# A change to a kernel

A Trainium2 kernel in raw Bass. Each change is traced through the code before it is run; then its result is given, and at the end why.

## The inputs

From the reference program:

~~~python
kernel_name = 'mk_gnn_ffn_d2_gnn_r8_e9f0b8'
~~~

The reference program's inputs, by name, type and shape:

~~~text
x: float32 [6250, 256]
src: int32 [100000]
dst: int32 [100000]
edge_weight: float32 [100000]
L0_gnn_W1: float32 [256, 256]
L0_gnn_al1: float32 [2, 128]
L0_gnn_ar1: float32 [2, 128]
L0_gnn_b1: float32 [2, 128]
L0_gnn_W2: float32 [256, 256]
L0_gnn_al2: float32 [1, 256]
L0_gnn_ar2: float32 [1, 256]
L0_gnn_b2: float32 [1, 256]
L0_ffn_Wg: float32 [256, 8]
L0_ffn_bg: float32 [8]
L0_ffn_W1: float32 [8, 256, 512]
L0_ffn_b1: float32 [8, 512]
L0_ffn_W2: float32 [8, 512, 256]
L0_ffn_b2: float32 [8, 256]
L1_gnn_W1: float32 [256, 256]
L1_gnn_b1: float32 [256]
L1_gnn_W2: float32 [256, 256]
L1_gnn_b2: float32 [256]
L1_gnn_gamma: float32 [256]
L1_gnn_beta: float32 [256]
L1_ffn_Wr: float32 [256, 8]
L1_ffn_br: float32 [8]
L1_ffn_W1: float32 [8, 256, 512]
L1_ffn_b1: float32 [8, 512]
L1_ffn_W2: float32 [8, 512, 256]
L1_ffn_b2: float32 [8, 256]
L1_ffn_gamma: float32 [256]
L1_ffn_beta: float32 [256]
~~~

## The kernel

This version passes the check below. Parts that the changes do not touch are left out, as marked.

~~~python
import concourse.bass as bass
from concourse import mybir
from contextlib import ExitStack
F32 = mybir.dt.float32
BF16 = mybir.dt.bfloat16
I32 = mybir.dt.int32
I16 = mybir.dt.int16
ALU = mybir.AluOpType
ACT = mybir.ActivationFunctionType
AX = mybir.AxisListType
N, D, E = 6250, 256, 100000
HALVES = D // 128
TILE, GROUP_TILES, WIN = 128, 8, 80
GE = TILE * GROUP_TILES
GROUPS = -(-E // GE)
EP = GROUPS * GE
TILES = EP // TILE
NT, CT = 112, 4
CH = NT * CT
CHUNKS = -(-N // CH)
NP = CHUNKS * CH
NA = NP + WIN
PAD_DST = N
UNROLL = 8
PAIR_TILES = 2 * GROUP_TILES
MAX_STEPS = GROUPS + -(-NP // WIN)
LOOPS = (GROUPS - 2) // UNROLL
LONG_LOOPS = -(-(MAX_STEPS - 2) // UNROLL)
# ... lines 29 to 41 left out
BIG = 1.0e30
EXPERTS, HID = 8, 512
HC = HID // 128
# ... lines 45 to 55 stand in the diff
        self.nc, self.name, self.ctx, self.sems = nc, name, ExitStack(), []
    def __enter__(self):
        return self
# ... lines 59 to 64 left out
    def sb(self, name, shape, dt=F32):
        return self.ctx.enter_context(self.nc.sbuf_tensor(f"{self.name}_{name}", shape, dt))
    def ps(self, name, shape, dt=F32):
        return self.ctx.enter_context(self.nc.psum_tensor(f"{self.name}_ps_{name}", shape, dt))
    def sem(self, name):
        self.sems.append(self.nc.alloc_semaphore(f"{self.name}_s_{name}"))
        return self.sems[-1]
    def block(self):
        return self.ctx.enter_context(self.nc.Block())
def make_identity(nc, pool, ident, sem):
    pool.memset(ident[:, :], 0.0).then_inc(sem, 1)
    pool.wait_ge(sem, 1)
    pool.affine_select(out=ident[:, :], in_=ident[:, :], compare_op=ALU.not_equal, fill=1.0, base=0,
                       pattern=[[-1, 128]], channel_multiplier=1).then_inc(sem, 1)
def plan_steps(nc, io, keep, dram):
    with Phase(nc, "plan") as ph:
        per = GROUP_TILES
# ... lines 82 to 87 left out
        last = ph.sb("last", [128, GROUPS], I32)
# ... lines 89 to 120 left out
        loaded, cols_in, iotas, made, stored, tabs, nils, agg_clear = (
            ph.sem(n) for n in ("loaded", "cols_in", "iotas", "made", "stored", "tabs", "nils", "agg_clear"))
        idsem = ph.sem("idsem")
        block = ph.block()
# ... lines 125 to 151 left out
        def _(act):
            act.wait_ge(nils, 1)
            pieces = [(r, min(r + 1280, NODE_ROWS)) for r in range(0, NODE_ROWS, 1280)]
            for lo, hi in pieces:
                act.dma_start(dram["agg"][lo:hi, :].rearrange("(p r) w -> p (r w)", p=128),
                              nil[:, 0:(hi - lo) // 128 * AGG_W]).then_inc(agg_clear, 16)
            for t, w in ((dram["h2"], D + 1), (dram["x2"], D)):
                act.dma_start(t[NP:NODE_ROWS, :].rearrange("(p r) w -> p (r w)", p=128), nil[:, 0:LEAD * w]).then_inc(agg_clear, 16)
            act.wait_ge(agg_clear, 16 * (len(pieces) + 2))
# ... lines 161 to 287 left out
class SecondRows:
# ... lines 289 to 353 left out
    def turn(self, pe, v, k):
# ... lines 355 to 380 left out
    def scale(self, dve, v, k, turn):
        dve.wait_ge(self.agg_in[k], turn * 16 + 16)
        heads_of = self.a[k][:, :].rearrange("p (h w) -> p h w", w=HEAD_W)
        dve.tensor_scalar(self.inv[:, :], heads_of[:, :, HEAD_W - 1], 1e-30, None, ALU.max)
        dve.drain()
        dve.reciprocal(self.inv[:, :], self.inv[:, :])
        dve.drain()
        dve.wait_ge(self.turned2, v + 1)
        for hf in range(HALVES):
            dve.tensor_scalar(self.h[k][:, hf * 128:(hf + 1) * 128], heads_of[:, hf, 0:128], self.inv[:, hf:hf + 1], None, ALU.mult)
        dve.drain().then_inc(self.h_ready2, 1)
    def split(self, dve, v, k):
# ... lines 393 to 405 left out
def edge_walk(nc, keep, dram, name, table, heads, nodes=None):
    H, gat = max(heads, 1), heads > 0
    HW = D // H + 1
    HS = HW + 2 if gat else HW
# ... lines 410 to 414 left out
    with Phase(nc, name) as ph:
        Z = [ph.sb(f"rows{k}", [128, PT, RW]) for k in range(UNROLL // 2)]
        idx = [ph.sb(f"idx{k}", [128, GROUP_TILES], I32) for k in range(UNROLL)]
# ... lines 418 to 421 left out
        S = [ph.sb(f"whot{k}", [128, H, GROUP_TILES, WIN]) for k in range(HOTS)]
# ... lines 423 to 428 left out
        if gat:
# ... lines 430 to 456 left out
            X, L = ph.sb("x", [128, 2, H, CT1]), ph.sb("l", [128, 2, H, CT1])
            LOADS = 16 * (2 + 2 + 2 + 2)
            inputs = [ph.sem(f"inputs{k}") for k in range(INS)]
            (cols4, el_turned, ends_ready, ends_turned, ins_ready, ins_turned, max_ready, x_ready, w_ready,
             sp_tick, row_tick) = (ph.sem(n) for n in (
                 "cols4", "el_turned", "ends_ready", "ends_turned", "ins_ready", "ins_turned", "max_ready",
                 "x_ready", "w_ready", "sp_tick", "row_tick"))
        gathered = [ph.sem(f"gathered{k}") for k in range(UNROLL)]
# ... lines 465 to 472 stand in the diff
        AHEAD = 2
        def row_of(eng, v):
            return eng.value_load(keep["seqtab"][0:1, bass.ds(v, 1)], min_val=0, max_val=NODE_ROWS - TILE)
        def pairs_left(eng):
            return eng.value_load(keep["tail"][0:1, 1:2], min_val=LEAST_TAIL // 2, max_val=NODE_TILES // 2)
        def turns(eng):
            return eng.value_load(keep["n0tab"][0:1, STEP_TAB:STEP_TAB + 1], min_val=LOOPS, max_val=LONG_LOOPS)
# ... lines 480 to 483 left out
        if gat:
            @block.sync
            def _(sp):
                def load(p, q):
                    sp.wait_ge(cols4, p + 1)
                    sp.sem_inc(sp_tick, 1)
                    for j in range(2):
# ... lines 491 to 494 left out
                        sp.dma_start(erw[q][:, j, :], er_rows[bass.ds(n0, WIN), :]).then_inc(inputs[q], 16)
                        sp.dma_start(R[q][j * GROUP_TILES * H:(j + 1) * GROUP_TILES * H, :],
                                     dram[f"reset{H}"][bass.ds(g * (GROUP_TILES * H), GROUP_TILES * H), :]) \
                          .then_inc(inputs[q], 16)
# ... lines 499 to 512 stand in the diff
                if node:
                    node.start_sp(sp)
# ... lines 515 to 523 left out
                if node:
# ... lines 525 to 528 left out
                    with sp.Fori(0, left) as i:
# ... lines 530 to 532 left out
                        node.store(sp, i * 2 + (u + 1), 0, row_of(sp, i * 2 + (u + 1)))
                    node.store(sp, left * 2 + u, 1, row_of(sp, left * 2 + u))
                    node.finish_sp(sp, [left + (n * (PAIRS // 2) + 1)] * 2)
# ... lines 536 to 548 stand in the diff
                pool.sem_inc(pool_tick, 1)
                for t in range(GROUP_TILES):
                    pool.indirect_dma_start(
                        out=Z[k // 2][:, k % 2 * GROUP_TILES + t, :], out_offset=None, in_=table,
                        in_offset=bass.IndirectOffsetOnAxis(ap=idx[k][:, t:t + 1], axis=0)).then_inc(gathered[k], 16)
# ... lines 554 to 560 left out
        def _(act):
            def copy_idx(s, k):
                g = group(act, s)
                act.activation(idx[k][:, :], keep["src"][:, bass.ds(g * GROUP_TILES, GROUP_TILES)],
                               ACT.Copy).then_inc(idx_ready, 1)
# ... lines 566 to 573 left out
            def exps(p, q):
# ... lines 575 to 577 left out
                act.activation(W[q][:, :, :], Dd[:, :, :], ACT.Exp, scale=-1.0).then_inc(w_ready, 1)
                act.wait_ge(w_ready, p + 1)
                act.sem_inc(act_tick, 1)
            def scale(s, k, w):
                act.wait_ge(hot0_ready, s + 1)
                act.wait_ge(done8, s + (UNROLL + 1 - HOTS))
                for t in range(GROUP_TILES):
                    col = k % 2 * GROUP_TILES + t
                    last = act.activation(S[k % HOTS][:, H - 1, t, :], S0[k % HOTS][:, t, :], ACT.Copy,
                                          scale=w[:, H - 1, col:col + 1] if gat else weight[k][:, t:t + 1])
                last.then_inc(scaled_ready, 1)
            def window(s, k, started):
# ... lines 590 to 593 left out
                act.activation(wsb[k % 2][:, :], P[k % 2][0:WIN, 0:AW], ACT.Copy).then_inc(win_ready2, 1)
                act.wait_ge(win_ready2, s + 3)
                act.dma_start(agg[bass.ds(n0, WIN), 0:AW], wsb[k % 2][:, :]).then_inc(stored, 16)
# ... lines 597 to 599 left out
            act.wait_ge(consts, 1)
# ... lines 601 to 883 left out
def layer_norm_stats(dve, x, stats, mv):
    for t in range(CT):
        dve.bn_stats(stats[:, t, :], x[:, t, :])
    dve.drain()
    for t in range(CT):
        dve.bn_aggr(mv[:, t, :], stats[:, t, :])
    dve.drain()
    dve.tensor_scalar(mv[:, :, 1:2], mv[:, :, 1:2], LN_EPS, None, ALU.add)
def normalise(dve, out, x, mv, rstd):
    dve.reciprocal(rstd[:, :], mv[:, :, 1])
    dve.drain()
    for t in range(CT):
        dve.tensor_scalar(out[:, t, :], x[:, t, :], mv[:, t, 0:1], rstd[:, t:t + 1], ALU.subtract, ALU.mult)
# ... lines 897 to 908 left out
def chunk_rows(ap, c):
    return ap[bass.ds(c * CH, CH), :].rearrange("(t p) w -> p t w", p=NT)
def attention_rows(nc, io, keep, dram):
    H = 2
    HW = D // H + 1
    HS, AW = HW + 2, D + 2 * H
# ... lines 915 to 929 left out
        stats = ph.sb("stats", [NT, CT, 6])
        mv = ph.sb("mv", [NT, CT, 2])
        rstd = ph.sb("rstd", [NT, CT])
# ... lines 933 to 937 left out
        w_in, augmented, var_ready, std_ready, h_used2, tr_ready = (sems[n] for n in (
            "w_in", "augmented", "var_ready", "std_ready", "h_used2", "tr_ready"))
        tr_used1, hT_ready, z_tiles8, z_copied4, er_done = (sems[n] for n in (
            "tr_used1", "hT_ready", "z_tiles8", "z_copied4", "er_done"))
        h_ready, ones_set, stored2, zeros, tick, ptick = (sems[n] for n in (
            "h_ready", "ones_set", "stored2", "zeros", "tick", "ptick"))
        x_in, store = (sems["x_in0"], sems["x_in1"]), (sems["store0"], sems["store1"])
        block = ph.block()
        TURNS = CHUNKS // 2
# ... lines 947 to 1058 left out
def after_attention(nc, io, keep, dram):
    ident = keep["ident"]
    with Phase(nc, "post") as ph:
# ... lines 1062 to 1065 left out
        before = ph.sb("before", [NT, EXPERTS, EXPERTS])
# ... lines 1067 to 1069 left out
        x1 = [ph.sb(f"x1{k}", [NT, CT, D]) for k in range(2)]
        h = [ph.sb(f"h{k}", [NT, CT, D]) for k in range(2)]
        stats, mv, rstd = ph.sb("stats", [NT, CT, 6]), ph.sb("mv", [NT, CT, 2]), ph.sb("rstd", [NT, CT])
# ... lines 1073 to 1083 left out
        x_in, agg_in, store = (x_in0, x_in1), (agg_in0, agg_in1), (store0, store1)
        block = ph.block()
        TURNS = CHUNKS // 2
# ... lines 1087 to 1115 left out
        def _(act):
            act.wait_ge(w_in, 64)
            def std(c, k, used):
                act.wait_ge(var_ready, c + 1)
                act.activation(mv[:, :, 1:2], mv[:, :, 1:2], ACT.Sqrt).then_inc(std_ready, 1)
                act.wait_ge(tr_ready, c + 1)
                for hf in range(HALVES):
                    last = act.activation(hT[:, hf, :], psT[hf][:, 0:CH], ACT.Copy)
                last.then_inc(hT_ready, 1)
            pipeline(act, (std, 1))
        @block.tensor
        def _(pe):
            pe.wait_ge(w_in, 64)
            def gate(c, k, used):
                pe.wait_ge(hT_ready, c + 1)
# ... lines 1131 to 1140 left out
        def _(dve):
            dve.wait_ge(w_in, 64)
            def residual(c, k, used):
                dve.wait_ge(agg_in[k], used * 16 + 16)
# ... lines 1145 to 1149 left out
                dve.wait_ge(stored2, c + 1)
# ... lines 1151 to 1156 left out
                dve.drain().then_inc(var_ready, 1)
                dve.wait_ge(std_ready, c + 1)
# ... lines 1159 to 1181 left out
def dispatch(nc, io, keep, dram):
    TT = CHUNKS * CT
    with Phase(nc, "disp") as ph:
# ... lines 1185 to 1187 left out
        within = ph.sb("within", [NT, TT, EXPERTS])
        tot = ph.sb("tot", [NT, EXPERTS, TT])
        run = ph.sb("run", [NT, EXPERTS, TT])
        flat1 = ph.sb("flat1", [NT, EXPERTS * TT])
        cnt, cnti = ph.sb("cnt", [NT, EXPERTS]), ph.sb("cnti", [NT, EXPERTS], I32)
        blk, blki = ph.sb("blk", [NT, EXPERTS]), ph.sb("blki", [NT, EXPERTS], I32)
# ... lines 1194 to 1220 stand in the diff
            sp.dma_start(keep["blktab"][:, 0:MAX_BLOCKS], dram["blk"]).then_inc(tab, 16)
            sp.wait_ge(tab, 32)
# ... lines 1223 to 1250 stand in the diff
            pe.wait_ge(iot, 2)
# ... lines 1252 to 1257 stand in the diff
            dve.memset(flat1[:, :], 1.0)
# ... lines 1259 to 1264 stand in the diff
            dve.drain()
            dve.tensor_tensor_scan(run[:, :, :].rearrange("p e t -> p (e t)"), flat1[:, :],
                                   tot[:, :, :].rearrange("p e t -> p (e t)"), 0.0, ALU.mult, ALU.add)
# ... lines 1268 to 1292 left out
            dve.tensor_copy(keep["blktab"][:, MAX_BLOCKS:MAX_BLOCKS + 1], nbh[:, :])
            dve.tensor_scalar(keep["blktab"][:, MAX_BLOCKS + 1:MAX_BLOCKS + 2], nbh[:, :], 1.0, None, ALU.subtract)
# ... lines 1295 to 1297 left out
            dve.tensor_scalar(hi[:, :, :], pos[:, :, :], -float(SLOTS), None, ALU.add)
            dve.drain()
# ... lines 1300 to 1317 stand in the diff
    with Phase(nc, "exp") as ph:
        W1 = [ph.sb(f"w1{k}", [128, HALVES, HID]) for k in range(2)]
# ... lines 1320 to 1324 left out
        g = [ph.sb(f"g{k}", [128, HC, BLOCK]) for k in range(2)]
        y = [ph.sb(f"y{k}", [128, BT, D]) for k in range(2)]
# ... lines 1327 to 1335 stand in the diff
        pair = ph.sem("pair")
        block = ph.block()
        LOADS = 4 * 16
        def turns(eng):
            return eng.value_load(keep["blktab"][0:1, MAX_BLOCKS:MAX_BLOCKS + 1], min_val=1, max_val=MAX_BLOCKS // 2)
        def all_but_one(eng):
            return eng.value_load(keep["blktab"][0:1, MAX_BLOCKS + 1:MAX_BLOCKS + 2], min_val=1,
                                  max_val=MAX_BLOCKS // 2 - 1)
        def ahead(eng, front, back):
            m = all_but_one(eng)
            front(0, 0, 0)
            with eng.Fori(0, m) as i:
                back(i * 2, 0, i, lambda: front(i * 2 + 1, 1, i))
                back(i * 2 + 1, 1, i, lambda: front(i * 2 + 2, 0, i + 1))
            back(m * 2, 0, m, lambda: front(m * 2 + 1, 1, m))
# ... lines 1351 to 1362 stand in the diff
                sp.sem_inc(tick, 1)
                for to, ap in ((W1, io["ffn_W1"][one, :, :].rearrange("o (k p) n -> p (o k) n", p=128)),
                               (W2, io["ffn_W2"][one, :, :].rearrange("o (k p) n -> p (o k) n", p=128)),
                               (b1, io["ffn_b1"][one, :, :].rearrange("o p k -> (o p) k")),
# ... lines 1367 to 1386 stand in the diff
                for k in range(2):
                    b = i * 2 + k
                    for hc in range(HC):
                        act.wait_ge(hid_done, b * HC + (hc + 1))
                        act.activation(g[k][:, hc, :], psH[hc % 2][:, 0:BLOCK], ACT.Gelu, bias=b1[k][:, hc:hc + 1]) \
                           .then_inc(g_ready, 1)
        @block.tensor
# ... lines 1394 to 1400 stand in the diff
                                            h[k][:, t, hf * 128:(hf + 1) * 128], ident[:, :])
                last.then_inc(tr_done, 1)
            def products(b, k, turn, next_transposes):
                def down(hc):
                    pe.wait_ge(g_ready, b * HC + (hc + 1))
# ... lines 1406 to 1409 left out
                pe.wait_ge(ins[k], turn * LOADS + LOADS)
                pe.wait_ge(hT_ready, b + 1)
                for hc in range(HC):
# ... lines 1413 to 1415 left out
                    last.then_inc(hid_done, 1)
# ... lines 1417 to 1421 left out
                down(HC - 1).then_inc(y_done, 1)
            ahead(pe, transposes, products)
# ... lines 1424 to 1439 stand in the diff
                dve.wait_ge(y_ready, b + 1)
                dve.sem_inc(psy_used2, 1)
                dve.sem_inc(block_used2, 1)
            ahead(dve, copy, rows)
def combine(nc, io, keep, dram):
    with Phase(nc, "comb") as ph:
        x1 = [ph.sb(f"x1{k}", [NT, CT, D]) for k in range(2)]
        ya = [ph.sb(f"ya{k}", [NT, 2, CT, D]) for k in range(2)]
# ... lines 1448 to 1519 stand in the diff
    ident, acc, agg, table = keep["ident"], keep["acc"], dram["agg"], dram["h2"]
    with Phase(nc, "walk3") as ph:
        Z = [ph.sb(f"rows{k}", [128, PT, HW]) for k in range(PAIRS)]
        idx = [ph.sb(f"idx{k}", [128, GROUP_TILES], I32) for k in range(UNROLL)]
# ... lines 1524 to 1526 left out
        S = [ph.sb(f"whot{k}", [128, GROUP_TILES, WIN]) for k in range(HOTS)]
# ... lines 1528 to 1532 left out
        gathered = [ph.sem(f"gathered{k}") for k in range(UNROLL)]
        (idx_ready, local_ready, hot0_ready, hot_ready, scaled_ready, done8, win_ready2, stored, consts, pool_tick,
         act_tick, pe_tick, dve_tick, sp_tick) = (ph.sem(n) for n in (
# ... lines 1536 to 1544 left out
        h2, x2, x3, h3 = ([ph.sb(f"n_{n}{k}", [TILE, D]) for k in range(2)] for n in ("h2_", "x2_", "x3_", "h3_"))
# ... lines 1546 to 1550 left out
        y_ready1, beta_rows = ph.sem("n_y_ready1"), ph.sem("n_beta_rows")
        stats = ph.sb("n_stats", [TILE, 6])
        mv1, mv2 = ph.sb("n_mv1", [TILE, 2]), [ph.sb(f"n_mv2{k}", [TILE, 2]) for k in range(2)]
        rstd, rstd3, shift = (ph.sb("n_" + n, [TILE, 1]) for n in ("rstd", "rstd3", "shift"))
        psA, psH, psRX, psT = (ph.ps("n_" + n, [128, 512]) for n in ("mean", "hid", "rows", "t"))
        psR, psX = psRX[:, 0:D], psRX[:, D:2 * D]
        agg_in, rows_in, x_landed, h_landed = ([ph.sem(f"n_{n}{k}") for k in range(2)]
                                               for n in ("agg_in", "rows_in", "x_landed", "h_landed"))
        (w_in, mean_ready2, mean_turned1, meanT_ready1, hid_done1, g_ready1, msg_done2, var1, std1, x3_ready2, var2,
         std2, norm_ready, h3_ready2, turned2, acc_done1) = (ph.sem("n_" + n) for n in (
             "w_in", "mean_ready2", "mean_turned1", "meanT_ready1", "hid_done1", "g_ready1", "msg_done2", "var1",
             "std1", "x3_ready2", "var2", "std2", "norm_ready", "h3_ready2", "turned2", "acc_done1"))
        block = ph.block()
        def row_of(eng, v):
            return eng.value_load(keep["seqtab"][0:1, bass.ds(v, 1)], min_val=0, max_val=NODE_ROWS - TILE)
        def turns(eng):
            return (eng.value_load(keep["n0tab"][0:1, STEP_TAB:STEP_TAB + 1], min_val=LOOPS, max_val=LONG_LOOPS),
                    eng.value_load(keep["n0tab"][0:1, STEP_TAB + 1:STEP_TAB + 2], min_val=LOOPS - 1,
                                   max_val=LONG_LOOPS - 1))
# ... lines 1570 to 1594 left out
        def _(sp):
# ... lines 1596 to 1605 left out
            def nodes(base, half, c, on):
                k = c % 2
                if on[0]:
                    row = bass.ds(row_of(sp, base + c), TILE)
# ... lines 1610 to 1616 left out
                if on[2]:
                    row = bass.ds(row_of(sp, base + (c - 2)), TILE)
# ... lines 1619 to 1621 left out
                if on[3]:
                    row = bass.ds(row_of(sp, base + (c - 3)), TILE)
# ... lines 1624 to 1626 left out
            def pair(base, half, c, turn, on, ahead):
# ... lines 1628 to 1642 left out
            def gather(s, k):
                pool.wait_ge(done8, s + 1)
                pool.wait_ge(idx_ready, s + 1)
                pool.sem_inc(pool_tick, 1)
                for t in range(GROUP_TILES):
                    pool.indirect_dma_start(
                        out=Z[k // 2][:, k % 2 * GROUP_TILES + t, :], out_offset=None, in_=table,
                        in_offset=bass.IndirectOffsetOnAxis(ap=idx[k][:, t:t + 1], axis=0)).then_inc(gathered[k], 16)
# ... lines 1651 to 1667 left out
            def scale(s, k):
                act.wait_ge(hot0_ready, s + 1)
                act.wait_ge(done8, s + (UNROLL + 1 - HOTS))
                for t in range(GROUP_TILES):
                    last = act.activation(S[k % HOTS][:, t, :], S0[k % HOTS][:, t, :], ACT.Copy,
                                          scale=weight[k][:, t:t + 1])
                last.then_inc(scaled_ready, 1)
# ... lines 1675 to 1929 left out
        before = ph.sb("before", [1, EXPERTS, EXPERTS])
        iot = ph.sb("iota", [1, EXPERTS])
# ... lines 1932 to 1938 left out
        ps = ph.ps("lg", [128, 512])
        w_in, mean_ready, logits, e_in, e_out, w2, bc = (ph.sem(n) for n in (
            "w_in", "mean_ready", "logits", "e_in", "e_out", "w2", "bc"))
        block = ph.block()
        @block.sync
        def _(sp):
            for t, a in ((Wr[:, :, :], io["Wr"].rearrange("(k p) n -> p k n", p=128)), (br[:, :], io["br"]),
                         (before[:, :, :], io["before"][0:1]), (iot[:, :], io["iota8"])):
                sp.dma_start(t, a).then_inc(w_in, 16)
            sp.wait_ge(w_in, 64)
        @block.tensor
        def _(pe):
            pe.wait_ge(w_in, 64)
            pe.wait_ge(mean_ready, 1)
            for hf in range(HALVES):
                last = pe.matmul(ps[0:1, 0:EXPERTS], mean[:, hf:hf + 1], Wr[:, hf, :], start=hf == 0, stop=hf == 1)
            last.then_inc(logits, 1)
            pe.wait_ge(w2, 1)
            pe.matmul(ps[:, 64:66], ones[:, :], tw[:, :], start=True, stop=True).then_inc(bc, 1)
        @block.scalar
        def _(act):
            for n in range(3):
                act.wait_ge(e_in, n + 1)
                w = EXPERTS if n < 2 else 2
                act.activation((ex if n < 2 else tw)[:, 0:w], (sc if n < 2 else tw)[:, 0:w], ACT.Exp).then_inc(e_out, 1)
# ... lines 1964 to 2022 left out
def batch_ffn(nc, io, keep, dram, out):
    acc = keep["acc"]
    FT = 4
# ... lines 2026 to 2028 left out
    with Phase(nc, "ffn") as ph:
# ... lines 2030 to 2041 left out
        stats, mv, rstd = ph.sb("stats", [128, FT, 6]), ph.sb("mv", [128, FT, 2]), ph.sb("rstd", [128, FT])
# ... lines 2043 to 2048 left out
        rows_in, store = (rows_in0, rows_in1), (store0, store1)
        block = ph.block()
# ... lines 2051 to 2120 left out
        def _(pe):
            pe.sem_inc(g_used2, 2)
            pe.wait_ge(scaled, 1)
            def up(c, u, tiles):
# ... lines 2125 to 2128 left out
                last.then_inc(hid_done, 1)
            def down(c, u, tiles):
                q, hc = divmod(u, HC)
                pe.wait_ge(g_ready, c * UNITS + (u + 1))
# ... lines 2133 to 2146 left out
        def _(dve):
# ... lines 2148 to 2156 left out
            def finish(c, k, used, tiles):
                wide = [128, tiles, D]
# ... lines 2159 to 2170 left out
                dve.drain().then_inc(var_ready, 1)
                dve.wait_ge(std_ready, c + 1)
# ... lines 2173 to 2176 left out
                dve.wait_ge(stored2, c + 1)
# ... lines 2178 to 2184 left out
def program(nc, io, out):
    def scratch(name, shape, dt=F32):
        return nc.dram_tensor(name, shape, dt).ap()
    dram = {
        "n0": scratch("step_n0", [1, STEP_TAB], I32), "g": scratch("step_group", [1, STEP_TAB], I32),
        "n0f": scratch("step_n0f", [1, STEP_TAB]), "reset1": scratch("seg_reset", [TILES, TILE + 1]), "reset2": scratch("seg_reset_twice", [2 * TILES, TILE + 1]), "rr": scratch("tile_reset", [GROUPS, 4 * GROUP_TILES]),
        "dst16": scratch("dst16", [GROUPS, GE], I16),
        "z2": scratch("z_two_heads", [NP, AGG_W + 4]), "er2": scratch("er_two_heads", [NA, 6], BF16),
# ... lines 2193 to 2199 stand in the diff
    with Phase(nc, "keep") as kp:
        keep = {
            "ident": kp.sb("ident", [128, 128]), "src": kp.sb("src", [128, TILES], I32),
            "ew": kp.sb("ew", [128, TILES]), "dst": kp.sb("dst", [128, TILES]),
            "winx": kp.sb("winx", [128, WIN]), "n0tab": kp.sb("n0tab", [1, STEP_TAB + 2], I32),
            "gtab": kp.sb("gtab", [1, STEP_TAB], I32), "minus_n0B": kp.sb("minus_n0B", [128, STEP_TAB]),
# ... lines 2206 to 2212 stand in the diff
            "rows1": lambda: attention_rows(nc, io, keep, dram),
            "walk1": lambda: edge_walk(nc, keep, dram, "walk1", dram["z2"], 2, lambda ph: SecondRows(ph, io, keep, dram)),
# ... lines 2215 to 2238 left out
    before = np.tril(np.ones((EXPERTS, EXPERTS), np.float32), -1)
# ... lines 2240 to 2274 left out
~~~

## The check

Each version is built for the chip and then run in the instruction-level simulator with its race detector on. The run must end, and the outputs must be finite and agree with the reference within bounds. A version can fail by a data race, a semaphore race, a deadlock, NaN or inf, wrong values, a read of memory that it has not written, or a refusal by the build. The simulator fills memory that was never written with NaN and refuses most reads of bytes that still belong to an earlier tile.

## Change 1, to the kernel above

~~~diff
--- before.py
+++ after.py
@@ -45,11 +45,8 @@
 LN_EPS = 1e-5
 BLOCK = 256
 MAX_BLOCKS = (2 * NP + EXPERTS * (BLOCK - 1)) // BLOCK
-LEAST_BLOCKS = 2 * NP // BLOCK
 SLOTS = MAX_BLOCKS * BLOCK
-TAIL_ROWS = (SLOTS - LEAST_BLOCKS * BLOCK) // 128
-CLEAR_ROWS = 2 * -(-SLOTS // (2 * GROUPS))
-SLOTS_CLEARED = (LONG_LOOPS * UNROLL + 6) * CLEAR_ROWS
+SLOT_COLS = SLOTS // 128
 CAPACITY = float(-(-N * 5 // (4 * EXPERTS)))
 class Phase:
     def __init__(self, nc, name):
@@ -465,8 +462,6 @@
         (idx_ready, local_ready, hot0_ready, hot_ready, scaled_ready, done8, win_ready2, stored, consts, pool_tick, act_tick, pe_tick, dve_tick) = (
             ph.sem(n) for n in ("idx_ready", "local_ready", "hot0_ready", "hot_ready", "scaled_ready", "done8", "win_ready2", "stored", "consts",
                                 "pool_tick", "act_tick", "pe_tick", "dve_tick"))
-        if name == "walk1":
-            clear, cleared, filled = ph.sb("clear", [128, TAIL_ROWS * D]), ph.sem("cleared"), ph.sem("filled")
         node = nodes(ph) if nodes else None
         block = ph.block()
         PAIRS = UNROLL // 2
@@ -499,14 +494,6 @@
                         sp.dma_start(rr[q][:, :, :, j, :],
                                      dram["rr"][one, :].rearrange("o (c h t) -> o c h t", c=2, h=2)[:, :, 0:H, :]) \
                           .then_inc(inputs[q], 16)
-                        if name == "walk1":
-                            sp.dma_start(dram["hs"][bass.ds((p * 2 + j) * CLEAR_ROWS, CLEAR_ROWS), :]
-                                         .rearrange("(p r) w -> p (r w)", r=2),
-                                         clear[0:CLEAR_ROWS // 2, 0:2 * D]).then_inc(filled, 16)
-                if name == "walk1":
-                    sp.wait_ge(cleared, 1)
-                    sp.dma_start(dram["ys"][LEAST_BLOCKS * BLOCK:SLOTS, :].rearrange("(p r) w -> p (r w)", p=128),
-                                 clear[:, 0:TAIL_ROWS * D]).then_inc(filled, 16)
                 n = turns(sp)
                 for p in range(AHEAD + 1):
                     load(p, p)
@@ -536,13 +523,8 @@
                 for p in range(AHEAD):
                     sp.wait_ge(inputs[(1 + p) % INS], n * LOADS + LOADS)
                 sp.sem_inc(sp_tick, 1)
-                if name == "walk1":
-                    sp.wait_ge(filled, n * (16 * UNROLL) + (48 + 32 * AHEAD))
-                    sp.sem_inc(sp_tick, 1)
         @block.gpsimd
         def _(pool):
-            if name == "walk1":
-                pool.memset(clear[:, :], 0.0).then_inc(cleared, 1)
             def gather(s, k):
                 pool.wait_ge(done8, s + 1)
                 pool.wait_ge(idx_ready, s + 1)
@@ -1194,27 +1176,25 @@
         upto, bend, off = (ph.sb(n, [NT, EXPERTS]) for n in ("upto", "bend", "off"))
         pos = ph.sb("pos", [NT, TT, EXPERTS])
         hi = ph.sb("hi", [NT, TT, EXPERTS])
-        slot = ph.sb("slot", [NT, 2, TT])
+        slot, sloti = ph.sb("slot", [NT, TT, 2]), ph.sb("sloti", [NT, TT, 2], I32)
+        col, coli, row = ph.sb("col", [NT, TT, 2]), ph.sb("coli", [NT, TT, 2], I32), ph.sb("row", [NT, TT, 2])
+        tok, toki = ph.sb("tok", [NT, TT, 2]), ph.sb("toki", [NT, TT, 2], I32)
+        line, linei = ph.sb("line", [NT, 128]), ph.sb("linei", [NT, 128], I32)
+        trash, trashi = ph.sb("trash", [128, 1]), ph.sb("trashi", [128, 1], I32)
+        PER = 2 * CT
+        is_row = [ph.sb(f"is_row{k}", [NT, PER, 128]) for k in range(2)]
+        is_col = [ph.sb(f"is_col{k}", [NT, PER, SLOT_COLS]) for k in range(2)]
+        who, second, pad = (ph.sb(n, [128, SLOT_COLS]) for n in ("who", "second", "pad"))
         lane, lanef = ph.sb("lane", [NT, 1], I32), ph.sb("lanef", [NT, 1])
         ecmp, ecnt, ecnti = ph.sb("ecmp", [NT, EXPERTS]), ph.sb("ecnt", [NT, 1]), ph.sb("ecnti", [NT, 1], I32)
         nbi, nbh = ph.sb("nbi", [1, 1], I32), ph.sb("nbh", [1, 1], I32)
-        rows = [ph.sb(f"rows{k}", [NT, CT, D]) for k in range(2)]
-        idx = [ph.sb(f"idx{k}", [NT, 2 * CT], I32) for k in range(2)]
-        psW, psS = ph.ps("within", [NT, 512]), ph.ps("tot", [NT, 512])
-        names = "tri_in counted slots rows_in0 rows_in1 scattered0 scattered1 idx_ready sent2 tick tab iot ptick".split()
-        (tri_in, counted, slots, rows_in0, rows_in1, scattered0, scattered1, idx_ready, sent2, tick, tab, iot,
-         ptick) = (ph.sem(n) for n in names)
-        rows_in, scattered = (rows_in0, rows_in1), (scattered0, scattered1)
+        psW, psS, psL = ph.ps("within", [NT, 512]), ph.ps("tot", [NT, 512]), ph.ps("list", [128, 512])
+        names = "tri_in counted slots made listed2 tab iot consts tick".split()
+        tri_in, counted, slots, made, listed2, tab, iot, consts, tick = (ph.sem(n) for n in names)
         block = ph.block()
-        TURNS = CHUNKS // 2
         @block.sync
         def _(sp):
             sp.dma_start(tri[:, :], io["upper"]).then_inc(tri_in, 16)
-            with sp.Fori(0, TURNS) as i:
-                for k in range(2):
-                    sp.wait_ge(sent2, i * 2 + (k + 1))
-                    sp.sem_inc(tick, 1)
-                    sp.dma_start(rows[k][:, :, :], chunk_rows(dram["h"], i * 2 + k)).then_inc(rows_in[k], 16)
             sp.wait_ge(slots, 1)
             sp.dma_start(dram["blk"].rearrange("o (p c) -> (o p) c", c=1), ecnti[0:MAX_BLOCKS, :]).then_inc(tab, 16)
             sp.wait_ge(tab, 16)
@@ -1223,28 +1203,10 @@
         @block.gpsimd
         def _(pool):
             pool.iota(lane[:, :], pattern=[[0, 1]], base=0, channel_multiplier=1).then_inc(iot, 1)
-            pool.wait_ge(slots, 1)
-            with pool.Fori(0, TURNS) as i:
-                for k in range(2):
-                    pool.wait_ge(rows_in[k], i * 16 + 16)
-                    pool.wait_ge(idx_ready, i * 2 + (k + 1))
-                    pool.sem_inc(ptick, 1)
-                    for q in range(2):
-                        for t in range(CT):
-                            pool.indirect_dma_start(
-                                out=dram["hs"], out_offset=bass.IndirectOffsetOnAxis(
-                                    ap=idx[k][:, q * CT + t:q * CT + t + 1], axis=0),
-                                in_=rows[k][:, t, :], in_offset=None, bounds_check=SLOTS - 1, oob_is_err=False) \
-                                .then_inc(scattered[k], 16)
-            for k in range(2):
-                pool.wait_ge(scattered[k], 16 * 2 * CT * TURNS)
-        @block.scalar
-        def _(act):
-            act.sem_inc(sent2, 2)
-            with act.Fori(0, TURNS) as i:
-                for k in range(2):
-                    act.wait_ge(scattered[k], i * (16 * 2 * CT) + 16 * 2 * CT)
-                    act.sem_inc(sent2, 1)
+            pool.iota(toki[:, :, :], pattern=[[NT, TT], [NP, 2]], base=1, channel_multiplier=1)
+            pool.iota(linei[:, :], pattern=[[1, 128]], base=0, channel_multiplier=0)
+            pool.iota(trashi[:, :], pattern=[[0, 1]], base=2 * NP + 1, channel_multiplier=1)
+            pool.drain().then_inc(consts, 1)
         @block.tensor
         def _(pe):
             pe.wait_ge(tri_in, 16)
@@ -1252,6 +1214,12 @@
             flat = mask[:, :, :].rearrange("p t e -> p (t e)")
             pe.matmul(psW[:, 0:TT * EXPERTS], tri[:, :], flat, start=True, stop=True)
             pe.matmul(psS[:, 0:TT * EXPERTS], ones[:, :], flat, start=True, stop=True).then_inc(counted, 1)
+            for c in range(CHUNKS):
+                pe.wait_ge(made, c + 1)
+                for u in range(PER):
+                    last = pe.matmul(psL[:, 0:SLOT_COLS], is_row[c % 2][:, u, :], is_col[c % 2][:, u, :],
+                                     start=c == 0 and u == 0, stop=c == CHUNKS - 1 and u == PER - 1)
+                last.then_inc(listed2, 1)
         @block.vector
         def _(dve):
             dve.memset(ones[:, :], 1.0)
@@ -1259,6 +1227,11 @@
             dve.drain().then_inc(iot, 1)
             dve.wait_ge(iot, 2)
             dve.tensor_copy(lanef[:, :], lane[:, :])
+            dve.wait_ge(consts, 1)
+            dve.tensor_copy(tok[:, :, :], toki[:, :, :])
+            dve.tensor_copy(line[:, :], linei[:, :])
+            dve.tensor_copy(trash[:, :], trashi[:, :])
+            dve.memset(keep["rows_of"][:, SLOT_COLS:SLOT_COLS + 4], 0.0)
             dve.wait_ge(counted, 1)
             dve.tensor_copy(tot[:, :, :], psS[:, 0:TT * EXPERTS].rearrange("p (t e) -> p e t", e=EXPERTS))
             dve.tensor_copy(within[:, :, :], psW[:, 0:TT * EXPERTS].rearrange("p (t e) -> p t e", e=EXPERTS))
@@ -1300,18 +1273,48 @@
             dve.tensor_tensor(pos[:, :, :], pos[:, :, :], mask[:, :, :], ALU.mult)
             dve.tensor_tensor(hi[:, :, :], hi[:, :, :], mask[:, :, :], ALU.mult)
             dve.drain()
-            dve.tensor_reduce(slot[:, 0, :], pos[:, :, :], axis=AX.X, op=ALU.max)
-            dve.tensor_reduce(slot[:, 1, :], hi[:, :, :], axis=AX.X, op=ALU.min)
-            dve.drain()
-            dve.tensor_scalar(slot[:, 1, :], slot[:, 1, :], float(SLOTS), None, ALU.add)
-            dve.drain()
-            dve.tensor_copy(keep["slot"][:, :, :], slot[:, :, :])
+            dve.tensor_reduce(slot[:, :, 0], pos[:, :, :], axis=AX.X, op=ALU.max)
+            dve.tensor_reduce(slot[:, :, 1], hi[:, :, :], axis=AX.X, op=ALU.min)
             dve.drain().then_inc(slots, 1)
-            with dve.Fori(0, TURNS) as i:
-                for k in range(2):
-                    dve.wait_ge(sent2, i * 2 + (k + 1))
-                    dve.tensor_copy(idx[k][:, :].rearrange("p (q t) -> p q t", q=2),
-                                    keep["slot"][:, :, bass.ds((i * 2 + k) * CT, CT)]).then_inc(idx_ready, 1)
+            dve.tensor_scalar(slot[:, :, 1], slot[:, :, 1], float(SLOTS), None, ALU.add)
+            dve.drain()
+            dve.tensor_copy(sloti[:, :, :], slot[:, :, :])
+            dve.drain()
+            dve.tensor_scalar(coli[:, :, :], sloti[:, :, :], 7, None, ALU.arith_shift_right)
+            dve.drain()
+            dve.tensor_copy(col[:, :, :], coli[:, :, :])
+            dve.drain()
+            dve.scalar_tensor_tensor(row[:, :, :], col[:, :, :], -128.0, slot[:, :, :], ALU.mult, ALU.add)
+            dve.drain()
+            for c in range(CHUNKS):
+                if c >= 2:
+                    dve.wait_ge(listed2, c - 1)
+                wide = [NT, PER, 128]
+                dve.tensor_tensor(is_row[c % 2][:, :, :], line[:, :].unsqueeze(1).to_broadcast(wide),
+                                  row[:, c * CT:(c + 1) * CT, :].rearrange("p t q -> p (t q)").unsqueeze(2).to_broadcast(wide),
+                                  ALU.is_equal)
+                for u in range(PER):
+                    t, q = c * CT + u // 2, u % 2
+                    last = dve.tensor_scalar(is_col[c % 2][:, u, :], line[:, 0:SLOT_COLS], col[:, t, q:q + 1], tok[:, t, q:q + 1],
+                                             ALU.is_equal, ALU.mult)
+                last.then_inc(made, 1)
+            dve.wait_ge(listed2, CHUNKS)
+            dve.tensor_copy(who[:, :], psL[:, 0:SLOT_COLS])
+            dve.drain()
+            dve.tensor_scalar(pad[:, :], who[:, :], 0.5, trash[:, 0:1], ALU.is_lt, ALU.mult)
+            dve.tensor_scalar(second[:, :], who[:, :], NP + 0.5, float(NP), ALU.is_gt, ALU.mult)
+            dve.tensor_scalar(who[:, :], who[:, :], 1.0, None, ALU.subtract)
+            dve.drain()
+            dve.tensor_tensor(pad[:, :], pad[:, :], who[:, :], ALU.add)
+            dve.tensor_tensor(second[:, :], who[:, :], second[:, :], ALU.subtract)
+            dve.drain()
+            dve.tensor_copy(keep["home"][:, 0:SLOT_COLS], pad[:, :])
+            for k in range(2):
+                dve.tensor_scalar(keep["home"][:, SLOT_COLS + k:SLOT_COLS + k + 1], trash[:, :], 1.0, None, ALU.subtract)
+            dve.tensor_scalar(second[:, :], second[:, :], 0.0, None, ALU.max)
+            dve.drain()
+            dve.tensor_copy(keep["rows_of"][:, 0:SLOT_COLS], second[:, :])
+            dve.drain()
 def experts(nc, io, keep, dram):
     ident = keep["ident"]
     BT = BLOCK // 128
@@ -1327,9 +1330,11 @@
         psT = ph.ps("t", [128, 512])
         psH = [ph.ps(f"hid{k}", [128, 512]) for k in range(2)]
         psY = [[ph.ps(f"y{k}{t}", [128, 512]) for t in range(BT)] for k in range(2)]
-        names = ("in0 in1 tr_done hT_ready hid_done g_ready y_done y_ready store0 store1 stored2 block_used2 "
+        idx = [ph.sb(f"idx{k}", [128, BT], I32) for k in range(2)]
+        home = [ph.sb(f"home{k}", [128, BT], I32) for k in range(2)]
+        names = ("in0 in1 tr_done hT_ready hid_done g_ready y_done y_ready store0 store1 block_used2 "
                  "psy_used2 tick").split()
-        (in0, in1, tr_done, hT_ready, hid_done, g_ready, y_done, y_ready, store0, store1, stored2, block_used2,
+        (in0, in1, tr_done, hT_ready, hid_done, g_ready, y_done, y_ready, store0, store1, block_used2,
          psy_used2, tick) = (ph.sem(n) for n in names)
         ins, store = (in0, in1), (store0, store1)
         rows_in, h_used2 = [ph.sem(f"rows_in{k}") for k in range(2)], ph.sem("h_used2")
@@ -1351,12 +1356,7 @@
             back(m * 2 + 1, 1, m, lambda: None)
         @block.sync
         def _(sp):
-            def load_rows(b, k, turn):
-                sp.wait_ge(h_used2, b + 1)
-                sp.sem_inc(tick, 1)
-                sp.dma_start(h[k][:, :, :], dram["hs"][bass.ds(b * BLOCK, BLOCK), :]
-                             .rearrange("(t p) w -> p t w", p=128)).then_inc(rows_in[k], 16)
-            def load_weights(b, k, turn, next_rows):
+            def load_weights(b, k):
                 e = sp.value_load(keep["blktab"][0:1, bass.ds(b, 1)], min_val=0, max_val=EXPERTS - 1)
                 one = bass.ds(e, 1)
                 sp.wait_ge(block_used2, b + 1)
@@ -1367,20 +1367,37 @@
                                (b2, io["ffn_b2"][one, :].to_broadcast([128, D]))):
                     t = to[k]
                     sp.dma_start(t[:, :, :] if len(t.shape) == 3 else t[:, :], ap).then_inc(ins[k], 16)
-                next_rows()
-            ahead(sp, load_rows, load_weights)
+            with sp.Fori(0, turns(sp)) as i:
+                for k in range(2):
+                    load_weights(i * 2 + k, k)
         @block.gpsimd
         def _(pool):
-            pool.sem_inc(stored2, 2)
-            with pool.Fori(0, turns(pool)) as i:
-                for k in range(2):
-                    b = i * 2 + k
-                    pool.wait_ge(y_ready, b + 1)
-                    pool.sem_inc(pair, 1)
-                    pool.dma_start(dram["ys"][bass.ds(b * BLOCK, BLOCK), :].rearrange("(t p) w -> p t w", p=128),
-                                   y[k][:, :, :]).then_inc(store[k], 16)
-                    pool.wait_ge(store[k], i * 16 + 16)
-                    pool.sem_inc(stored2, 1)
+            def gather(b, k, turn):
+                pool.wait_ge(h_used2, b + 1)
+                pool.sem_inc(pair, 1)
+                for t in range(BT):
+                    pool.indirect_dma_start(
+                        out=h[k][:, t, :], out_offset=None, in_=dram["h"],
+                        in_offset=bass.IndirectOffsetOnAxis(ap=idx[k][:, t:t + 1], axis=0)).then_inc(rows_in[k], 16)
+            def scatter(b, k, turn, next_gather):
+                next_gather()
+                pool.wait_ge(y_ready, b + 1)
+                pool.sem_inc(pair, 1)
+                for t in range(BT):
+                    pool.indirect_dma_start(
+                        out=dram["ys"], out_offset=bass.IndirectOffsetOnAxis(ap=home[k][:, t:t + 1], axis=0),
+                        in_=y[k][:, t, :], in_offset=None).then_inc(store[k], 16)
+            pool.wait_ge(h_used2, 2)
+            for k in range(2):
+                for t in range(BT):
+                    pool.indirect_dma_start(
+                        out=dram["ys"], out_offset=bass.IndirectOffsetOnAxis(ap=home[k][:, t:t + 1], axis=0),
+                        in_=y[k][:, t, :], in_offset=None).then_inc(store[k], 16)
+            ahead(pool, gather, scatter)
+            m = all_but_one(pool)
+            for k in range(2):
+                pool.wait_ge(store[k], m * (16 * BT) + 2 * 16 * BT)
+                pool.sem_inc(pair, 1)
         @block.scalar
         def _(act):
             with act.Fori(0, turns(act)) as i:
@@ -1394,7 +1411,7 @@
         def _(pe):
             pe.sem_inc(block_used2, 2)
             def transposes(b, k, turn):
-                pe.wait_ge(rows_in[k], turn * 16 + 16)
+                pe.wait_ge(rows_in[k], turn * (16 * BT) + 16 * BT)
                 for hf in range(HALVES):
                     for t in range(BT):
                         last = pe.transpose(psT[:, hf * BLOCK + t * 128:hf * BLOCK + (t + 1) * 128],
@@ -1424,16 +1441,21 @@
         @block.vector
         def _(dve):
             dve.sem_inc(psy_used2, 2)
-            dve.sem_inc(h_used2, 2)
+            for k in range(2):
+                dve.tensor_copy(idx[k][:, :], keep["rows_of"][:, k * BT:(k + 1) * BT])
+                dve.tensor_copy(home[k][:, :], keep["home"][:, SLOT_COLS:SLOT_COLS + BT])
+                dve.memset(y[k][:, :, :], 0.0)
+            dve.drain().then_inc(h_used2, 2)
             def copy(b, k, turn):
                 dve.wait_ge(tr_done, b + 1)
                 dve.tensor_copy(hT[k][:, :, :], psT[:, :].rearrange("p (h n) -> p h n", h=HALVES)) \
                    .then_inc(hT_ready, 1)
-                dve.sem_inc(h_used2, 1)
+                dve.tensor_copy(idx[k][:, :], keep["rows_of"][:, bass.ds((b + 2) * BT, BT)]).then_inc(h_used2, 1)
             def rows(b, k, turn, next_copy):
                 next_copy()
                 dve.wait_ge(y_done, b + 1)
-                dve.wait_ge(stored2, b + 1)
+                dve.wait_ge(store[k], turn * (16 * BT) + 16 * BT)
+                dve.tensor_copy(home[k][:, :], keep["home"][:, bass.ds(b * BT, BT)])
                 for t in range(BT):
                     last = dve.tensor_tensor(y[k][:, t, :], psY[k][t][:, 0:D], b2[k][:, :], ALU.add)
                 last.then_inc(y_ready, 1)
@@ -1448,72 +1470,73 @@
         x2 = [ph.sb(f"x2{k}", [NT, CT, D]) for k in range(2)]
         h2 = [ph.sb(f"h2{k}", [NT, CT, D + 1]) for k in range(2)]
         y = ph.sb("y", [NT, CT, D])
-        idx = [ph.sb(f"idx{k}", [NT, 2 * CT], I32) for k in range(2)]
-        stats, mv, rstd = ph.sb("stats", [NT, CT, 6]), ph.sb("mv", [NT, CT, 2]), ph.sb("rstd", [NT, CT])
-        names = ("x1_in0 x1_in1 y_in0 y_in1 idx_ready used2 var_ready std_ready h2_ready store0 store1 stored2 tick "
-                 "ptick atick").split()
-        (x1_in0, x1_in1, y_in0, y_in1, idx_ready, used2, var_ready, std_ready, h2_ready, store0, store1, stored2,
-         tick, ptick, atick) = (ph.sem(n) for n in names)
-        x1_in, y_in, store = (x1_in0, x1_in1), (y_in0, y_in1), (store0, store1)
+        stats, rstd = ph.sb("stats", [NT, CT, 6]), ph.sb("rstd", [NT, CT])
+        mv = [ph.sb(f"mv{k}", [NT, CT, 2]) for k in range(2)]
+        names = ("x1_in0 x1_in1 y_in0 y_in1 used2 x2_ready var_ready std_ready h2_ready x2_store0 x2_store1 h2_store0 "
+                 "h2_store1 tick ptick atick").split()
+        (x1_in0, x1_in1, y_in0, y_in1, used2, x2_ready, var_ready, std_ready, h2_ready, x2_store0, x2_store1, h2_store0,
+         h2_store1, tick, ptick, atick) = (ph.sem(n) for n in names)
+        x1_in, y_in, x2_store, h2_store = (x1_in0, x1_in1), (y_in0, y_in1), (x2_store0, x2_store1), (h2_store0, h2_store1)
         block = ph.block()
         TURNS = CHUNKS // 2
         @block.sync
         def _(sp):
-            sp.sem_inc(stored2, 2)
-            with sp.Fori(0, TURNS) as i:
-                for k in range(2):
-                    sp.wait_ge(h2_ready, i * 2 + (k + 1))
-                    sp.sem_inc(tick, 1)
-                    sp.dma_start(chunk_rows(dram["x2"], i * 2 + k), x2[k][:, :, :]).then_inc(store[k], 16)
-                    sp.dma_start(chunk_rows(dram["h2"], i * 2 + k), h2[k][:, :, :]).then_inc(store[k], 16)
-                    sp.wait_ge(store[k], i * 32 + 32)
-                    sp.sem_inc(stored2, 1)
+            for k in range(2):
+                sp.sem_inc(x2_store[k], 16)
+                sp.sem_inc(h2_store[k], 16)
+            def put_x2(c, k, used):
+                sp.wait_ge(x2_ready, c + 1)
+                sp.sem_inc(tick, 1)
+                sp.dma_start(chunk_rows(dram["x2"], c), x2[k][:, :, :]).then_inc(x2_store[k], 16)
+            def put_h2(c, k, used):
+                sp.wait_ge(h2_ready, c + 1)
+                sp.sem_inc(tick, 1)
+                sp.dma_start(chunk_rows(dram["h2"], c), h2[k][:, :, :]).then_inc(h2_store[k], 16)
+            pipeline(sp, (put_x2, 1), (put_h2, 0))
+            for k in range(2):
+                sp.wait_ge(x2_store[k], 16 * TURNS + 16)
+                sp.wait_ge(h2_store[k], 16 * TURNS + 16)
         @block.gpsimd
         def _(pool):
             with pool.Fori(0, TURNS) as i:
                 for k in range(2):
-                    pool.wait_ge(used2, i * 2 + (k + 1))
-                    pool.wait_ge(idx_ready, i * 2 + (k + 1))
+                    c = i * 2 + k
+                    pool.wait_ge(used2, c + 1)
                     pool.sem_inc(ptick, 1)
                     for q in range(2):
-                        for t in range(CT):
-                            pool.indirect_dma_start(
-                                out=ya[k][:, q, t, :], out_offset=None, in_=dram["ys"],
-                                in_offset=bass.IndirectOffsetOnAxis(ap=idx[k][:, q * CT + t:q * CT + t + 1], axis=0),
-                                bounds_check=SLOTS - 1, oob_is_err=False).then_inc(y_in[k], 16)
+                        pool.dma_start(ya[k][:, q, :, :], chunk_rows(dram["ys"][q * NP:(q + 1) * NP, :], c)).then_inc(y_in[k], 16)
         @block.scalar
         def _(act):
             def load(c, k, used):
                 act.wait_ge(used2, c + 1)
                 act.sem_inc(atick, 1)
                 act.dma_start(x1[k][:, :, :], chunk_rows(dram["x1"], c)).then_inc(x1_in[k], 16)
-                act.activation(idx[k][:, :].rearrange("p (q t) -> p q t", q=2),
-                               keep["slot"][:, :, bass.ds(c * CT, CT)], ACT.Copy).then_inc(idx_ready, 1)
             def std(c, k, used):
                 act.wait_ge(var_ready, c + 1)
-                act.activation(mv[:, :, 1:2], mv[:, :, 1:2], ACT.Sqrt).then_inc(std_ready, 1)
+                act.activation(mv[k][:, :, 1:2], mv[k][:, :, 1:2], ACT.Sqrt).then_inc(std_ready, 1)
             pipeline(act, (load, 1), (std, 0))
         @block.vector
         def _(dve):
             dve.sem_inc(used2, 2)
             for k in range(2):
                 dve.memset(h2[k][:, :, D:D + 1], 1.0)
-            with dve.Fori(0, TURNS) as i:
-                for k in range(2):
-                    c = i * 2 + k
-                    dve.wait_ge(x1_in[k], i * 16 + 16)
-                    dve.wait_ge(y_in[k], i * (16 * 2 * CT) + 16 * 2 * CT)
-                    dve.wait_ge(stored2, c + 1)
-                    dve.tensor_tensor(y[:, :, :], ya[k][:, 0, :, :], ya[k][:, 1, :, :], ALU.add)
-                    dve.drain()
-                    dve.tensor_tensor(x2[k][:, :, :], y[:, :, :], x1[k][:, :, :], ALU.add)
-                    dve.drain()
-                    dve.sem_inc(used2, 1)
-                    layer_norm_stats(dve, x2[k], stats, mv)
-                    dve.drain().then_inc(var_ready, 1)
-                    dve.wait_ge(std_ready, c + 1)
-                    normalise(dve, h2[k][:, :, 0:D], x2[k], mv, rstd)
-                    dve.drain().then_inc(h2_ready, 1)
+            def add(c, k, used):
+                dve.wait_ge(y_in[k], used * 32 + 32)
+                dve.tensor_tensor(y[:, :, :], ya[k][:, 0, :, :], ya[k][:, 1, :, :], ALU.add)
+                dve.drain()
+                dve.wait_ge(x1_in[k], used * 16 + 16)
+                dve.wait_ge(x2_store[k], used * 16 + 16)
+                dve.tensor_tensor(x2[k][:, :, :], y[:, :, :], x1[k][:, :, :], ALU.add)
+                dve.drain().then_inc(x2_ready, 1)
+                dve.sem_inc(used2, 1)
+                layer_norm_stats(dve, x2[k], stats, mv[k])
+                dve.drain().then_inc(var_ready, 1)
+            def scale(c, k, used):
+                dve.wait_ge(std_ready, c + 1)
+                dve.wait_ge(h2_store[k], used * 16 + 16)
+                normalise(dve, h2[k][:, :, 0:D], x2[k], mv[k], rstd)
+                dve.drain().then_inc(h2_ready, 1)
+            pipeline(dve, (add, 1), (scale, 0))
 def mean_walk(nc, io, keep, dram):
     HW, PT = D + 1, PAIR_TILES
     PAIRS, HOTS, LOCAL_AHEAD = UNROLL // 2, 4, 4
@@ -2193,7 +2216,7 @@
         "z1": scratch("z_one_head", [NODE_ROWS, D + 3]), "er1": scratch("er_one_head", [NODE_ROWS, 3], BF16),
         "agg": scratch("agg", [NODE_ROWS + WIN, AGG_W]),
         "x1": scratch("x1", [NP, D]), "x2": scratch("x2", [NODE_ROWS, D]), "h2": scratch("h2", [NODE_ROWS, D + 1]),
-        "h": scratch("h", [NP, D]), "hs": scratch("h_slots", [SLOTS_CLEARED, D]), "ys": scratch("y_slots", [SLOTS, D]),
+        "h": scratch("h", [NP, D]), "ys": scratch("y_tokens", [2 * NP + 128, D]),
         "blk": scratch("block_expert", [1, MAX_BLOCKS], I32),
         "x3": scratch("x3", [NODE_ROWS, D]), "h3": scratch("h3", [NODE_ROWS, D]),
     }
@@ -2206,7 +2229,8 @@
             "nodeB": kp.sb("nodeB", [128, STEP_TAB]), "carry": kp.sb("carry", [128, STEP_TAB]),
             "seqtab": kp.sb("seqtab", [1, MAX_UNITS], I32), "tail": kp.sb("tail", [1, 2], I32), "expert": kp.sb("expert", [1, 2], I32),
             "expert_w": kp.sb("expert_w", [128, 2]), "mask": kp.sb("mask", [NT, CHUNKS * CT, EXPERTS]),
-            "slot": kp.sb("slot", [NT, 2, CHUNKS * CT], I32), "blktab": kp.sb("blktab", [1, MAX_BLOCKS + 2], I32),
+            "rows_of": kp.sb("rows_of", [128, SLOT_COLS + 4], I32), "home": kp.sb("home", [128, SLOT_COLS + 4], I32),
+            "blktab": kp.sb("blktab", [1, MAX_BLOCKS + 2], I32),
         }
         steps = {
             "plan": lambda: plan_steps(nc, io, keep, dram),
~~~

### Trace

1. Hunks in order.
 - Constants: LEAST_BLOCKS, TAIL_ROWS, CLEAR_ROWS and SLOTS_CLEARED go; SLOT_COLS comes.
 - edge_walk: `clear`, `cleared`, `filled` and their DMAs and waits go (three hunks).
 - dispatch: row loads, scatters and scalar block go. New: iotas, `is_row`/`is_col`, bank `psL`, semaphores `made`, `listed2`, `consts`, and the tables keep["rows_of"] and keep["home"].
 - experts: `hs` load becomes an indirect gather from dram["h"] through `idx[k]`; the `ys` store becomes an indirect scatter through `home[k]`; `stored2` goes and `store[k]` is awaited by Vector.
 - combine: plain reads of `ys`, `mv` doubled, separate x2/h2 store semaphores, two-stage pipelines.
 - program: `hs` goes, `ys` is [2*NP+128, D]; keep["slot"] is replaced.

2. Numbers. CH = 448, CHUNKS = 14, NP = 6272, TT = 56, MAX_BLOCKS = 14584 // 256 = 56, SLOTS = 14336, SLOT_COLS = 112, PER = 8, BT = 2. The new `ys` has 12672 rows.

3. Removed clears. `filled` loses both its increments and its only printed wait; `cleared` loses its memset and its wait. `LOADS = 16 * (2 + 2 + 2 + 2)` counts four DMAs for each of two j, and `filled` was never in it. The clears supplied data for padding slots and unvisited blocks; step 8 checks whether any such row is still read.

4. Token codes. `toki` holds 1 + p + 112t + 6272q: q=0 spans 1..6272 and q=1 spans 6273..12544. `trashi` spans 12545..12672. GpSimd drains before `consts`, and Vector waits on it before its copies. All these integers are below 2^24, so fp32 is exact.

5. Slot to column and row. `slot` is copied to int32, shifted right by 7 to `coli`, copied to `col`; `row` = -128*col + slot. Slot 14335 gives col 111, row 127. Each dependent pair has a `dve.drain()` between. `is_row` flattens "p t q -> p (t q)", so u = 2t+q locally, and `is_col` uses `t, q = c * CT + u // 2, u % 2`: the same order. Both pointer scalars, `col` and `tok`, are F32, meeting the same-dtype rule.

6. List matmul. Stationary [112,128], moving [112,112], output `psL[:, 0:112]` on 128 partitions, within one bank. `start` holds only at c=0,u=0 and `stop` only at c=13,u=7, so one group of 112 matmuls sums. Does buffer reuse race? For c=2 Vector waits `listed2` >= 1, so chunk 0 has been consumed; for c=13 it waits 12, chunk 11. TensorE waits `made` >= c+1, incremented by the last of nine in-order Vector writes. The read of `psL` follows `listed2` >= 14. No other group opens in that bank. Closed.

7. Decode. Empty slot: who=0, pad = 12545+p, then who-1 = -1, sum 12544+p, at most 12671: in bounds. `second` becomes -1 and is clamped to 0, a valid row. Filled slot q=1: (tok-1)-6272 is the token. `who` is rewritten in place directly after two readers; the Trainium skill's Vector page says the next op does not start until the pipeline is empty, so the reads precede the write.

8. Does every row of `ys` that combine reads get written? Two experts per token give at most (12544+2040)//256 = 56 blocks, so no slot has a column past 111. The selection lines are left out, but the removed LEAST_BLOCKS = 2*NP // BLOCK counted two slots for every one of the NP tokens, padding included. Each (token, q) then has one slot and one scattered row. Trash rows are not read, since combine takes `dram["ys"][q * NP:(q + 1) * NP, :]`. Closed on the printed lines.

9. Table bounds. The last front has b=55 and reads rows_of columns 114..115; the table has 116, with 112..115 zeroed. `home` is read at b*2, at most 110..111, and initially at 112..113, both written by the k loop. Columns 114..115 of `home` are never read.

10. Gather order. Vector's drain adds 2 to `h_used2` after writing idx, home and y. Gather 0 waits 1, gather 1 waits 2, gather 2 waits 3. The third unit comes from copy(0), after `tr_done` >= 1, which followed `rows_in[0]` >= 32; so h[0] and idx[0] are free, and that same instruction writes idx[0] for block 2. TensorE's turn*32+32 matches two DMAs. Closed.

11. Scatter order. The priming pair lifts store[k] to 32. rows(0) waits 32, then rewrites home[0] and y[0], and y_ready=1 releases scatter 0, reaching 64. rows(2) waits 64. The last wait is m*32+64 = 32*(turns+1), exactly all DMAs. Only one pair per semaphore is in flight, so no partial count is mistaken.

12. Hang? GpSimd issues gather 0, gather 1, then waits y_ready 1. rows(0) calls copy(1), which needs gather 1: already issued. copy(2) needs gather 2, issued after scatter 0, which needs only rows(0). Sync's weights still wait `block_used2` >= b+1 with 2 primed. The tail back(m*2+1) has no front. No cycle.

13. Do two scatters overlap in DRAM? Yes. The four priming scatters all target rows 12544+p with no wait between them, and padding slots of different columns share these rows too. The DMA page says DMAs on one queue are not ordered in completion, so this is an unordered write-write overlap. Within one DMA the rows are unique, and no one reads them, so values are safe. Whether the detector reports it turns on how it sees rows reached through an index table. The old dispatch kept several scatters to `hs` in flight without a finding, but to distinct rows; this does not close the question.

14. Combine semaphores. `y_in[k]` gets two DMAs, 32 per turn, matching. x2_store[k] is primed to 16, then one DMA per turn: add(2) waits 32, the store of chunk 0. The final wait 16*7+16 = 128 matches. The DMA page advises that a DMA semaphore be dedicated and 0 at first use; here Sync raises it by 16 first. No DMA on it can start until add(0) has passed its wait for 16, so each wait has one meaning; whether a check enforces the advice is not shown.

15. Combine order. `pipeline` is left out; taking stage 1 as one ahead, as the old (load, 1), (std, 0) suggests, Vector runs add0, add1, scale0, add2, scale1. Sync runs x2(0), x2(1), h2(0), x2(2). ACT runs load0, load1, std0, load2. add2 needs load2, which follows std0, itself released by add0. scale2 needs h2(0), already issued. `mv[k]` is reused by add(c+2) after scale(c) drained; `y`, `stats` and `rstd` are each finished before reuse. No cycle.

16. Space. Keep grows by 928 - 448 = 480 bytes per partition; walk1 sheds 14336. In dispatch the two pairs of masks take 15360 against 8192 of removed rows. The total for the mean walk cannot be formed.

17. Weighing: counts, bounds and values close. The riskiest new access is the scatter into the shared trash rows. Its values are closed by the combine slice ending at 2*NP, but its write-write order is not closed and is the first candidate for a failure, as a data race. The primed DMA semaphores come next. Since nothing reads those rows and everything else closes, a pass is somewhat more likely.

Verdict before the run: it passes the check (chance of passing: 62 in 100).

### Result

The version failed with a data race.

~~~text
RaceCondition: Single-core race (core 0)
WRITE(y_tokens) without proper synchronization with prior op WRITE(y_tokens) that updates exp_s_store0 to 16, but this WRITE only waited on exp_s_store0 >= 0 since its last clear or decrement (129 increments before that are not counted). Both are SDMA packets (numbered per (queue, engine) ring, over the whole run, in the order their producers registered them): prior is packet #1611 on SWDGE queue 0 (qPoolDynamic) engine 0; current is packet #1612 on SWDGE queue 0 (qPoolDynamic) engine 0: same ring (engine 0), but no packet from #1611 up to (not including) #1612 carries DMB or WB, and a bit on  [cut]
Prior Instruction I-8353 :  PL DMACopy out=[dt.float32@y_tokens_set:[[256, 12672], [1, 256]]] in=[dt.float32@exp_y0_set:[[512, 128], [1, 256]], dt.int32@exp_home0_set:[[2, 128], [1, 1]], R[Pool_last_index_8351]] queue=qPoolDynamic mode=Copy oob_is_err=True cce_op=AluOpType.bypass single_packet=False ant_dge_precooked=False  update:S[exp_s_store0]+=16
Current Instruction I-8356 :  PL DMACopy out=[dt.float32@y_tokens_set:[[256, 12672], [1, 256]]] in=[dt.float32@exp_y0_set+256:[[512, 128], [1, 256]], dt.int32@exp_home0_set+1:[[2, 128], [1, 1]], R[Pool_last_index_8354]] queue=qPoolDynamic mode=Copy oob_is_err=True cce_op=AluOpType.bypass single_packet=False ant_dge_precooked=False  update:S[exp_s_store0]+=16
~~~

## Trying a fix

Step 13 found this fault: I-8353 and I-8356 are the priming scatters through `exp_home0` columns 0 and 1, both naming rows 12544 to 12671 of `y_tokens`. Padding columns repeat those rows, so the patch gives every column, primed ones included, its own trash rows.

~~~diff
--- before.py
+++ after.py
@@ -1181,5 +1181,5 @@
         tok, toki = ph.sb("tok", [NT, TT, 2]), ph.sb("toki", [NT, TT, 2], I32)
         line, linei = ph.sb("line", [NT, 128]), ph.sb("linei", [NT, 128], I32)
-        trash, trashi = ph.sb("trash", [128, 1]), ph.sb("trashi", [128, 1], I32)
+        trash, trashi = ph.sb("trash", [128, SLOT_COLS + 4]), ph.sb("trashi", [128, SLOT_COLS + 4], I32)
         PER = 2 * CT
         is_row = [ph.sb(f"is_row{k}", [NT, PER, 128]) for k in range(2)]
@@ -1206,5 +1206,5 @@
             pool.iota(toki[:, :, :], pattern=[[NT, TT], [NP, 2]], base=1, channel_multiplier=1)
             pool.iota(linei[:, :], pattern=[[1, 128]], base=0, channel_multiplier=0)
-            pool.iota(trashi[:, :], pattern=[[0, 1]], base=2 * NP + 1, channel_multiplier=1)
+            pool.iota(trashi[:, :], pattern=[[128, SLOT_COLS + 4]], base=2 * NP + 1, channel_multiplier=1)
             pool.drain().then_inc(consts, 1)
         @block.tensor
@@ -1302,5 +1302,5 @@
             dve.tensor_copy(who[:, :], psL[:, 0:SLOT_COLS])
             dve.drain()
-            dve.tensor_scalar(pad[:, :], who[:, :], 0.5, trash[:, 0:1], ALU.is_lt, ALU.mult)
+            dve.scalar_tensor_tensor(pad[:, :], who[:, :], 0.5, trash[:, 0:SLOT_COLS], ALU.is_lt, ALU.mult)
             dve.tensor_scalar(second[:, :], who[:, :], NP + 0.5, float(NP), ALU.is_gt, ALU.mult)
             dve.tensor_scalar(who[:, :], who[:, :], 1.0, None, ALU.subtract)
@@ -1310,6 +1310,5 @@
             dve.drain()
             dve.tensor_copy(keep["home"][:, 0:SLOT_COLS], pad[:, :])
-            for k in range(2):
-                dve.tensor_scalar(keep["home"][:, SLOT_COLS + k:SLOT_COLS + k + 1], trash[:, :], 1.0, None, ALU.subtract)
+            dve.tensor_scalar(keep["home"][:, SLOT_COLS:SLOT_COLS + 4], trash[:, SLOT_COLS:SLOT_COLS + 4], 1.0, None, ALU.subtract)
             dve.tensor_scalar(second[:, :], second[:, :], 0.0, None, ALU.max)
             dve.drain()
@@ -1444,5 +1443,5 @@
             for k in range(2):
                 dve.tensor_copy(idx[k][:, :], keep["rows_of"][:, k * BT:(k + 1) * BT])
-                dve.tensor_copy(home[k][:, :], keep["home"][:, SLOT_COLS:SLOT_COLS + BT])
+                dve.tensor_copy(home[k][:, :], keep["home"][:, SLOT_COLS + k * BT:SLOT_COLS + (k + 1) * BT])
                 dve.memset(y[k][:, :, :], 0.0)
             dve.drain().then_inc(h_used2, 2)
@@ -2217,5 +2216,5 @@
         "agg": scratch("agg", [NODE_ROWS + WIN, AGG_W]),
         "x1": scratch("x1", [NP, D]), "x2": scratch("x2", [NODE_ROWS, D]), "h2": scratch("h2", [NODE_ROWS, D + 1]),
-        "h": scratch("h", [NP, D]), "ys": scratch("y_tokens", [2 * NP + 128, D]),
+        "h": scratch("h", [NP, D]), "ys": scratch("y_tokens", [2 * NP + 128 * (SLOT_COLS + 4), D]),
         "blk": scratch("block_expert", [1, MAX_BLOCKS], I32),
         "x3": scratch("x3", [NODE_ROWS, D]), "h3": scratch("h3", [NODE_ROWS, D]),
~~~

Trash row 12544 + 128 * column + p is distinct for all 116 columns; the last is 27391 in a tensor of 27392 rows. Each column is scattered once, so no two scatters share a row, and the semaphore counts stay as they were. The two tables grow by 920 bytes per partition together, and only in dispatch. The primed store semaphores in combine have not been reached yet and remain the main risk, so a pass is likely but not sure. Chance of passing: 77 in 100.

The patched version passed the check.

The run confirms that separate trash rows remove the race, and that the primed store semaphores in combine pass too; the patched version was not run on a chip. The patch cures the fault: no wait is added, so the scatters may still overlap in time. It costs 14720 more rows of scratch. "Each column is scattered once" is too strong: columns of unvisited blocks are not scattered, so it is at most once. That filled slots of different columns name different rows rests on the left-out lines that choose the experts and the positions.

## Why change 1 failed

Within one ring a write after an earlier write is not ordered, and nothing is ordered across engines, so unwaited scatters need distinct rows. Before the change, the `ys` stores wrote a separate slice per block, and GpSimd waited on `store[k]` after each. On a chip the failing version would likely lose nothing: combine reads only below row 12544, so the order of trash writes is immaterial (not run).

The trace in hindsight. Step 13 found the overlap. The error is in its weighing and in step 17, which let "nothing reads those rows" count toward a pass. The check fails on a data race, not only on wrong values, and step 13 had already cited the rule that one queue does not order two DMAs. The two priming columns of `home` are printed as equal, so those scatters name the same rows on every schedule.

Step 7 also closed too easily: it rests on the next Vector operation waiting for an empty pipeline, while the same page adds that an operation which is not held starts earlier. The patched version keeps that in-place rewrite of `who`. It also keeps the primed `x2_store` and `h2_store` that step 14 raised, and no fault was reported at either place.

To carry over. When a change sends unused slots of several unwaited scatters to spare rows, check that the rows differ between DMAs: by the message, an unordered second write fails the check even if the rows are never read.
